# Attention over two context kinds, then a routed expert layer

A Trainium2 kernel in raw Bass, and a series of changes to it. Each change is traced through the code, then its result is given.

The first block runs attention, except the last group's output projection, over four groups of 512 tokens, and part of the routing. Each engine except sync calls `pipeline` with its own step list, where a lead of 0, 1 or 2 says how many groups ahead a step works; rounds -2 and -1 form the prologue, and `setup` functions prepare the weights there. Products with the weights use a high and a low F32R half of each operand, so the scalar engine copies `w_raw` into `w_hi` and `wo_hi`, and the vector engine subtracts to make `w_lo` and `wo_lo`, ordered by `s_centred`, `s_w_hi` and `s_w_lo`. Per-group semaphores in `sems`, some seeded through `AHEAD`, order most other reads and writes of SBUF and PSUM. The second block runs the experts in 24 chunks per group through three slots.

## The inputs

The reference program's inputs, by name, type and shape:

~~~text
x: float32 [32, 64, 256]
ctx_1024: float32 [32, 64, 128]
L0_xattn_Wq: float32 [256, 256]
L0_xattn_bq: float32 [256]
L0_xattn_Wk: float32 [128, 256]
L0_xattn_bk: float32 [256]
L0_xattn_Wv: float32 [128, 256]
L0_xattn_bv: float32 [256]
L0_xattn_Wkv_dca: float32 [128, 512]
L0_xattn_bkv_dca: float32 [512]
L0_xattn_qn_w: float32 [16]
L0_xattn_qn_b: float32 [16]
L0_xattn_kn_w: float32 [16]
L0_xattn_kn_b: float32 [16]
L0_xattn_kn_dca_w: float32 [16]
L0_xattn_kn_dca_b: float32 [16]
L0_xattn_Wo: float32 [256, 256]
L0_xattn_bo: float32 [256]
L0_ffn_gate_weight: float32 [32, 256]
L0_ffn_gate_up_proj: float32 [32, 192, 256]
L0_ffn_down_proj: float32 [32, 256, 96]
L0_ffn_layer_alpha: float32 []
~~~

## The kernel

This version passes the check below. Parts that the changes do not touch are left out, as marked.

~~~python
import numpy as np
import concourse.bass as bass
from concourse import mybir
from concourse.bass import ds
F32 = mybir.dt.float32
F32R = mybir.dt.float32r
ALU = mybir.AluOpType
ACT = mybir.ActivationFunctionType
AX = mybir.AxisListType.X
P = 128
BATCH, SEQ, D = 32, 64, 256
TOKENS = BATCH * SEQ
CTX, DCA = 128, 16
MAIN = SEQ - DCA
HEADS, HD = 16, 16
HC = HEADS // 2
RT = 4
EXPERTS, INTER, TOP_K = 32, 96, 8
TAU = 0.05
LN_EPS, HEAD_EPS = 1e-5, 1e-6
GROUP = 512
GROUPS = TOKENS // GROUP
PAIRS = GROUP // P
KC = D // P
CHUNKS = EXPERTS * INTER // P
SLOTS = 3
CREDIT = 3
LAG = 2
ROUTER_AT = 5
AHEAD_SPLIT = 4
W_Q, B_Q, PART_K = 0, 512, 768
W_KM, W_KD, B_K, PART_V = 768, 1024, 1280, 1536
W_VM, W_VD, B_V, W_O, B_O, W_G, W_END = 1536, 1792, 2048, 2304, 2816, 3072, 3136
C_ID, C_ODD, C_ALL, C_KIND, C_END = 0, 128, 130, 258, 386
PAR_QW, PAR_QB, PAR_K, PAR_ALPHA, PAR_END = 0, 1, 2, 6, 7
def build(nc, x, yT, w_attn, consts, params, w_up, w_down, out, c_dram):
    place = [nc.sbuf_base + (-nc.sbuf_base) % 64]
    top = nc.sbuf_usable_end
    def at(cursor, name, shape, dt=F32):
        size = int(np.prod(shape[1:])) * 4
        t = nc.alloc_sbuf_tensor_at(name, shape, dt, offset=cursor[0])
        cursor[0] += size + (-size) % 32
        assert cursor[0] <= top, (name, cursor[0], top)
        return t
    x2_hi = at(place, "x2_hi", [P, KC, TOKENS], F32R)
    x2_lo = at(place, "x2_lo", [P, KC, TOKENS], F32R)
    x1 = at(place, "x1", [P, GROUPS * PAIRS, D])
# ... lines 48 to 63 left out
    a1 = [place[0]]
    w_hi = at(a1, "w_hi", [P, W_O], F32R)
    w_lo = at(a1, "w_lo", [P, W_O], F32R)
    ones_kind = at(a1, "ones_kind", [P, P], F32R)
    y_raw = at(a1, "y_raw", [P, TOKENS])
# ... lines 69 to 75 left out
    prob = [at(a1, f"prob{i}", [P, HEADS, SEQ]) for i in range(2)]
    w_raw = at(raw_at, "w_raw", [P, W_END])
    assert raw_at[0] <= a1[0]
    v_diag = at(a1, "v_diag", [P, 2 * PAIRS, HC, 2, HD])
# ... lines 80 to 89 left out
    kn = at(both, "kn", [P, PAIRS, D])
    wo_hi = at(both, "wo_hi", [P, W_END - W_O], F32R)
    wo_lo = at(both, "wo_lo", [P, W_END - W_O], F32R)
    ones_all = at(both, "ones_all", [P, P], F32R)
    par = at(both, "par", [P, PAR_END])
# ... lines 95 to 105 left out
    F2 = nc.alloc_psum_tensor("F2", [P, 2, 512], F32)
    M2 = nc.alloc_psum_tensor("M2", [P, 2, 512], F32)
    S4 = nc.alloc_psum_tensor("S4", [P, 4, 512], F32)
    CT = S4[0:EXPERTS, 3, :]
    LATE = S4[:, 2:4, :]
    LAST = GROUPS - 1
    PER = dict(
        x_in=16, var1=1, seed1=1, xn=4, xT=2, x_hi=2, x_lo=2, y_hi=2, y_lo=2, q=2, k=2,
        q_sq=2, k_sq=2, ssq=4, seed2=2, qn=2, kn=2, qT=2, kT=2, qT_sb=2, k_diag=2, v=4, v_diag=4,
        s=4, s_sub=4, s_exp=4, s_rcp=4, prob=4, pT=8, pT_sb=8, ctx=4, c_hi=2, c_lo=2, o=2, res=2, var2=1,
        seed3=1, xn2=4, x2T=2, x2_hi=2, x2_lo=2, logitT=1, logitT_sb=1, logit=1, l_sub=1, l_exp=1, kept=1, comb=1, keep=32,
        dve=0,
    )
    sems = {n: nc.alloc_semaphore(f"s_{n}") for n in PER}
    s_cT, s_c_sb, s_c_out = (nc.alloc_semaphore(n) for n in ("s_cT", "s_c_sb", "s_c_out"))
    s_const, s_y_raw, s_wq, s_w, s_centred, s_w_hi, s_w_lo, s_ones, s_zero_y, s_raw, s_ln, s_hold, s_late_ln, s_late_dve = (
        nc.alloc_semaphore(n) for n in
        ("s_const", "s_y_raw", "s_wq", "s_w", "s_centred", "s_w_hi", "s_w_lo", "s_ones", "s_zero_y", "s_raw", "s_ln",
         "s_hold", "s_late_ln", "s_late_dve"))
    DVE_LINKS = 27
    LN_PER = 4
    AHEAD = dict(v=1, s=1, s_sub=1, ctx=1, res=1, l_sub=1, qT=1, v_diag=1 + 1, prob=1, o=1 + 2, keep=1)
    def per_group(engine, g):
        def wait(name, n):
            assert n > 0 or n + AHEAD[name] > 0
            engine.wait_ge(sems[name], g * PER[name] + n + AHEAD.get(name, 0))
        return wait
    def splits(hi, lo):
        return ((hi, 0), (hi, 1), (lo, 0))
    def pipeline(engine, steps, *chains, setup={}, late=(), between={}):
        for g in (-2, -1):
            for step, lead in steps:
                if g + lead >= 0:
                    step(g + lead)
                    if g == -2 and step in setup:
                        setup[step]()
        before = [c.n for c in chains]
        with engine.Fori(0, GROUPS - 2) as g:
            for c in chains:
                c.base = g * c.per_round
            for step, lead in steps:
                step(g + lead)
            for c, n in zip(chains, before):
                assert c.n - n == c.per_round, (c.n - n)
        for c, n in zip(chains, before):
            c.base, c.n = 0, n + (GROUPS - 2) * c.per_round
        for g in (GROUPS - 2, GROUPS - 1):
            for step, lead in steps:
                if g + lead < GROUPS and not (g == LAST and step in late):
                    step(g + lead)
                for further, group in between.get((g, step), ()):
                    further(group)
    class Chain:
        def __init__(self, engine, sem, per_round):
            self.engine, self.sem, self.per_round, self.n, self.base = engine, sem, per_round, 0, 0
# ... lines 161 to 164 left out
        def need(self, n):
            self.engine.wait_ge(self.sem, self.base + n)
# ... lines 167 to 173 left out
    def tensor_steps(pe, o_banks, x2_banks):
        T = nc.tensor
# ... lines 176 to 179 left out
        def project(dst_banks, bias, w_col, name):
            hi, lo = (wo_hi, wo_lo) if name == "o" else (w_hi, w_lo)
            for j in range(2):
                if name == "o":
# ... lines 184 to 192 left out
        def transposes(wait, name_in, per, src, dst, name_out, free=None):
            for c in range(KC):
                if free:
                    free(c)
                for p in range(PAIRS):
                    if c == 0 and p % per == 0:
                        wait(name_in, p // per + 1)
                    ins = T.transpose(dst[:, c, p * P:(p + 1) * P], src[:, p, c * P:(c + 1) * P], ident)
                ins.then_inc(sems[name_out], 1)
        wait_o = [None]
        def project_o(g):
            wait_o[0] = per_group(pe, g)
            wait_o[0]("s_sub", 4)
            project(o_banks, B_O - W_O, 0, "o")
        def x2_transposes(g):
            transposes(per_group(pe, g), "xn2", 1, kn, x2_banks, "x2T")
        def logits(g):
            wait = per_group(pe, g)
            wait("x2_lo", 2)
            for c in range(KC):
                w = slice(W_G - W_O + c * EXPERTS, W_G - W_O + (c + 1) * EXPERTS)
                ins = split_product(x2_banks[0:EXPERTS, 0, :], (wo_hi[:, w], wo_lo[:, w]),
                                    (f_hi[:, c, :], f_lo[:, c, :]), c == 0, c == KC - 1)
            ins.then_inc(sems["logitT"], 1)
        def logit_transposes(g):
            per_group(pe, g)("logitT_sb", 1)
            pe.sem_inc(s_hold, 1)
# ... lines 220 to 223 left out
        def combined_transposes(g):
            pe.wait_ge(sems["comb"], g + 1)
            if g:
                pe.wait_ge(s_c_sb, g)
            for p in range(PAIRS):
                ins = T.transpose(CT[:, p * P:(p + 1) * P], combined[:, g * PAIRS + p, :], ident)
            ins.then_inc(s_cT, 1)
        return (split_product, project, transposes), (project_o, x2_transposes, logits, logit_transposes, combined_transposes)
    def scalar_steps(act, lns, x2_banks):
        A = nc.scalar
        def seed(src, tmp, dst, scale, eps_col, name):
            lns.link(A.activation(tmp, src, ACT.Ln, scale=scale, bias=eps[:, eps_col:eps_col + 1]))
            A.activation(dst, tmp, ACT.Exp, scale=-0.5).then_inc(sems[name], 1)
        def seed3(g):
            wait = per_group(act, g)
            wait("var2", 1)
            seed(mv[:, 1, :, 1], ln[:, 1, :], rl[:, 1, :], 1.0, 0, "seed3")
        def x2_high(g):
            wait = per_group(act, g)
            for c in range(KC):
                wait("x2T", c + 1)
                A.activation(f_hi[:, c, :], x2_banks[:, c, :], ACT.Copy).then_inc(sems["x2_hi"], 1)
        def copy_logits(g):
            per_group(act, g)("logitT", 1)
            A.activation(experts_major, x2_banks[0:EXPERTS, 0, :], ACT.Copy).then_inc(sems["logitT_sb"], 1)
        def logit_exp(g):
            wait = per_group(act, g)
            wait("l_sub", 1)
            A.activation(rt[:, 0], rt[:, 0], ACT.Exp).then_inc(sems["l_exp"], 1)
        def copy_combined(g, dst):
            act.wait_ge(s_cT, g + 1)
            A.activation(dst, CT, ACT.Copy).then_inc(s_c_sb, 1)
        return seed, (seed3, x2_high, copy_logits, logit_exp), copy_combined
    def vector_steps(dve, chain, o_banks, x2_banks):
        V = nc.vector
# ... lines 259 to 277 left out
        def apply_norm(dst, g, i, wait, var_name, seed_name, out_name):
# ... lines 279 to 281 left out
            for p in range(PAIRS):
                V.tensor_scalar(dst[:, p, :], x1[:, ds(g * PAIRS + p, 1), :].rearrange("p a d -> p (a d)"),
                                mv[:, i, p, 0:1], rl[:, i, p:p + 1], ALU.subtract, ALU.mult)\
                    .then_inc(sems[out_name], 1)
        def residual(g):
            wait = per_group(dve, g)
            for j in range(2):
# ... lines 289 to 293 left out
            moments(g, 1, "var2")
        def norm2(g):
            apply_norm(kn, g, 1, per_group(dve, g), "var2", "seed3", "xn2")
        def x2_low(g):
            wait = per_group(dve, g)
            for c in range(KC):
# ... lines 300 to 302 left out
        L = x2_banks[:, 1, 0:PAIRS * EXPERTS].rearrange("p (a e) -> p a e", e=EXPERTS)
        wide = [P, PAIRS, EXPERTS]
        def col(i):
            return r1[:, i, :].unsqueeze(2).broadcast_to(wide)
        def router_max(g):
            wait = per_group(dve, g)
            wait("logit", 1)
# ... lines 310 to 313 left out
        alpha = par[:, PAR_ALPHA:PAR_ALPHA + 1]
        def router_keep(g):
            per_group(dve, g)("l_exp", 1)
            V.tensor_copy(combined[:, ds(g * PAIRS, PAIRS), :], rt[:, 0]).then_inc(sems["kept"], 1)
        def of_group(g):
            return combined[:, g * PAIRS:(g + 1) * PAIRS, :]
        def router_top(g):
# ... lines 321 to 333 left out
            all_w = chain.mark(V.tensor_tensor(weight, e, col(1), ALU.mult))
            chain.need(in_top)
            in_top = chain.mark(V.tensor_scalar(scaled, top_w, alpha, None, ALU.mult))
            chain.need(all_w)
            V.tensor_scalar(active, weight, alpha, TAU, ALU.mult, ALU.is_ge)
            chain.need(in_top)
        def router_fallback(g):
            e = of_group(g)
            lk(V.tensor_reduce(r1[:, 2, :], scaled, axis=AX, op=ALU.max))
            in_top = chain.mark(V.tensor_tensor(is_max, scaled, r1[:, 2, :].unsqueeze(2)
                                                .broadcast_to([P, PAIRS, TOP_K]), ALU.is_equal))
            V.tensor_scalar(r1[:, 3, :], r1[:, 2, :], TAU, None, ALU.is_lt)
            chain.need(in_top)
            in_top = chain.mark(V.tensor_tensor(is_max, is_max, top, ALU.mult))
            V.scalar_tensor_tensor(active, marked, 0.0, active, ALU.is_lt, ALU.mult)
            chain.need(in_top)
            lk(V.tensor_reduce(candidate[:, :, 0:1], is_max, axis=AX, op=ALU.max))
            hold()
# ... lines 352 to 354 left out
        def router_weights(g):
# ... lines 356 to 361 left out
            V.tensor_tensor(of_group(g), active, col(4), ALU.mult).then_inc(sems["comb"], 1)
        return (newton, moments, apply_norm), (residual, norm2, x2_low, router_max, router_keep, router_top, router_fallback, router_weights)
    with nc.Block() as block:
        @block.sync
        def _(sp):
            for name, n in AHEAD.items():
                sp.sem_inc(sems[name], n)
            sp.dma_start(x1[:, 0:PAIRS, :], x[:, 0:PAIRS, :]).then_inc(sems["x_in"], 16)
            sp.dma_start(con[:], consts).then_inc(s_const, 16)
            sp.dma_start(par[:], params).then_inc(s_const, 16)
            sp.dma_start(y_raw[:], yT).then_inc(s_y_raw, 16)
            for g in range(1, GROUPS):
                sp.wait_ge(sems["x_in"], 16 * g)
                sp.dma_start(x1[:, g * PAIRS:(g + 1) * PAIRS, :], x[:, g * PAIRS:(g + 1) * PAIRS, :])\
                    .then_inc(sems["x_in"], 16)
            for i in range(4):
                n = CHUNKS // 4
                sp.dma_start(up_raw[:, i * n:(i + 1) * n], w_up[:, i * n:(i + 1) * n]).then_inc(s_raw, 16)
            with sp.Fori(0, LAST) as g:
                keep_x2(sp, g)
            sp.wait_ge(s_c_sb, 1)
            sp.dma_start(c_dram[:, 0:GROUP], c_first).then_inc(s_c_out, 16)
            sp.wait_ge(sems["keep"], 32 * LAST + AHEAD["keep"])
        kinds = ((0, MAIN), (MAIN, SEQ))
        @block.gpsimd
        def _(pool):
            G = nc.gpsimd
            G.memset(v_diag[:], 0.0)
            for t in (*y_hi, *y_lo):
                last = G.memset(t[:].bitcast(F32), 0.0)
            last.then_inc(s_zero_y, 1)
            pool.wait_ge(s_zero_y, 1)
            pool.wait_ge(s_y_raw, 16)
            def context_low(g):
                wait = per_group(pool, g)
                y = y_raw[:, ds(g * GROUP, GROUP)].rearrange("p (a b s) -> p a b s", b=2, s=SEQ)
                for i, (a, b) in enumerate(kinds):
                    wait("y_hi", i + 1)
                    for t, n in ((0, 2), (2, 1)):
                        ins = G.tensor_tensor(y_lo[i][:, :, t:t + n, a:b], y[:, :, 0:n, a:b],
                                              y_hi[i][:, :, t:t + n, a:b].bitcast(F32), ALU.subtract)
                    ins.then_inc(sems["y_lo"], 1)
            def normalise(p):
                def step(g):
                    wait = per_group(pool, g)
                    wait("s_rcp", p + 1)
                    for i, (a, b) in enumerate(kinds):
                        t = prob[p % 2][:, :, a:b]
                        ins = G.tensor_tensor(t, t, sm[:, p % 2, i, :].unsqueeze(2).broadcast_to([P, HEADS, b - a]),
                                              ALU.mult)
                    ins.then_inc(sems["prob"], 1)
                return step
            pipeline(pool, [(context_low, 1), (normalise(2), 0), (normalise(3), 0), (normalise(0), 1),
                            (normalise(1), 1)])
        @block.scalar
        def _(act):
            A = nc.scalar
            act.dma_start(w_raw[:, 0:PART_K], w_attn[:, 0:PART_K]).then_inc(s_wq, 16)
            act.dma_start(w_raw[:, PART_K:], w_attn[:, PART_K:]).then_inc(s_w, 16)
            A.preload_act_table_set("natural_log_exp_and_others")
            act.wait_ge(s_const, 32)
            A.activation(ones_all[:], con[:, C_ALL:C_ALL + P], ACT.Copy).then_inc(s_ones, 1)
            A.activation(ones_kind[:], con[:, C_KIND:C_KIND + P], ACT.Copy).then_inc(s_ones, 1)
            def weights_high():
                act.wait_ge(s_centred, 1)
                A.activation(w_hi[:, 0:PART_K], w_raw[:, 0:PART_K], ACT.Copy).then_inc(s_w_hi, 1)
                act.wait_ge(s_w, 16)
                A.activation(w_hi[:, PART_V:], w_raw[:, PART_V:W_O], ACT.Copy)
                A.activation(wo_hi[:], w_raw[:, W_O:], ACT.Copy).then_inc(s_w_hi, 1)
                act.wait_ge(s_centred, 2)
                A.activation(w_hi[:, PART_K:PART_V], w_raw[:, PART_K:PART_V], ACT.Copy).then_inc(s_w_hi, 1)
                act.wait_ge(s_y_raw, 16)
                act.wait_ge(s_zero_y, 1)
            lns = Chain(act, s_ln, 4)
            seed, late, copy_combined = scalar_steps(act, lns, M2)
            seed3, x2_high, copy_logits, logit_exp = late
            def context_high(g):
                wait = per_group(act, g)
                y = y_raw[:, ds(g * GROUP, GROUP)].rearrange("p (a b s) -> p a b s", b=2, s=SEQ)
                wait("v", 0)
                for i, (a, b) in enumerate(kinds):
                    for t, n in ((0, 2), (2, 1)):
                        ins = A.activation(y_hi[i][:, :, t:t + n, a:b], y[:, :, 0:n, a:b], ACT.Copy)
                    ins.then_inc(sems["y_hi"], 1)
            def seed1(g):
                wait = per_group(act, g)
                wait("var1", 1)
                seed(mv[:, 0, :, 1], ln[:, 0, :], rl[:, 0, :], 1.0, 0, "seed1")
            def x_high(g):
                wait = per_group(act, g)
                wait("o", -2)
                for c in range(KC):
                    wait("xT", c + 1)
                    A.activation(f_hi[:, c, :], F2[:, c, :], ACT.Copy).then_inc(sems["x_hi"], 1)
            def squares(i):
                def step(g):
                    wait = per_group(act, g)
                    name = "qk"[i]
                    for j in range(2):
                        wait(name, j + 1)
                        if i:
                            wait("ssq", j + 1)
                        A.activation(sq[j][:], F2[:, j, :], ACT.Square).then_inc(sems[name + "_sq"], 1)
                return step
            def seed2(i):
                def step(g):
                    wait = per_group(act, g)
                    wait("ssq", 2 * i + 2)
                    seed(ss[:, i, :], nw[:, 0, :], rs[:, i, :], 1.0 / HD, 1, "seed2")
                return step
# ... lines 472 to 488 left out
            def diagonal_v(p):
                def step(g):
                    wait = per_group(act, g)
                    wait("v", p + 1)
                    wait("ctx", 0)
                    v = F2[:, p % 2, :].rearrange("p (t h e d) -> p t h e d", t=2, e=2, d=HD)
                    A.activation(v_diag[0:SEQ, 2 * p:2 * p + 2, :, 0, :], v[0:SEQ, :, :, 0, :], ACT.Copy)
                    A.activation(v_diag[SEQ:P, 2 * p, :, 1, :], v[SEQ:P, 1, :, 1, :], ACT.Copy)
                    A.activation(v_diag[SEQ:P, 2 * p + 1, :, 1, :], v[SEQ:P, 0, :, 1, :], ACT.Copy).then_inc(sems["v_diag"], 1)
                return step
            def exps(p):
                def step(g):
                    wait = per_group(act, g)
                    wait("s_sub", p + 1)
                    t = prob[p % 2][:].rearrange("p h s -> p (h s)")
                    A.activation(t, t, ACT.Exp, scale=HD ** -0.5).then_inc(sems["s_exp"], 1)
                return step
            def copy_pT(p, j):
                def step(g):
                    wait = per_group(act, g)
                    wait("ctx", max(p - 1, 0))
                    wait("pT", 2 * p + j + 1)
                    A.activation(pT[p % 2][:, 4 * j:4 * j + 4, :].rearrange("p a b -> p (a b)"),
                                 M2[:, 0, :], ACT.Copy).then_inc(sems["pT_sb"], 1)
                return step
            def ctx_high(j):
                def step(g):
                    wait = per_group(act, g)
                    wait("ctx", 2 * j + 2)
                    wait("keep", 0)
                    A.activation(f_hi[:, :, j * 256:(j + 1) * 256].rearrange("p c (a t) -> p a c t", t=P),
                                 M2[:, 1, :].rearrange("p (a c t) -> p a c t", c=KC, t=P), ACT.Copy)\
                        .then_inc(sems["c_hi"], 1)
                return step
            pipeline(act, [
                (squares(0), 1), (copy_pT(0, 0), 0), (copy_pT(0, 1), 0), (seed2(0), 1), (copy_pT(1, 0), 0),
                (context_high, 1), (exps(2), 0), (copy_pT(1, 1), 0), (queries, 1), (ctx_high(0), 0),
                (exps(3), 0), (squares(1), 1), (copy_pT(2, 0), 0), (seed2(1), 1), (copy_pT(2, 1), 0),
                (copy_pT(3, 0), 0), (copy_pT(3, 1), 0), (ctx_high(1), 0), (seed1, 2), (keys, 1), (diagonal_v(0), 1), (diagonal_v(1), 1), (diagonal_v(2), 1), (diagonal_v(3), 1),
                (seed3, 0), (x_high, 2), (exps(0), 1), (x2_high, 0), (copy_logits, 0), (logit_exp, 0), (exps(1), 1)], lns, setup={x_high: weights_high}, late=late)
            copy_combined(0, c_first)
        @block.vector
        def _(dve):
            V = nc.vector
            chain = Chain(dve, sems["dve"], DVE_LINKS)
            lk = chain.link
            (newton, moments, apply_norm), late = vector_steps(dve, chain, S4, M2)
            residual, norm2, x2_low, router_max, router_keep, *router = late
            V.memset(r8[:, 4], -3.0)
            V.memset(eps[:, 0:1], LN_EPS)
            V.memset(eps[:, 1:2], HEAD_EPS)
            dve.wait_ge(s_zero_y, 1)
            def centre(a, b):
                n = (b - a) // HD
                v = w_raw[:, a:b].rearrange("p (h d) -> p h d", d=HD)
                mean = ss[:, 0, 0:n]
                lk(V.tensor_reduce(mean, v, axis=AX, op=ALU.add))
                lk(V.tensor_scalar(mean, mean, 1.0 / HD, None, ALU.mult))
                V.tensor_tensor(v, v, mean.unsqueeze(2).broadcast_to([P, n, HD]), ALU.subtract).then_inc(s_centred, 1)
            def weights_low(hi, lo, a, b, made, bias, base=0):
                dve.wait_ge(s_w_hi, made)
                t, c = slice(a - base, b - base), slice(bias - base, bias - base + D)
                lk(V.tensor_tensor(lo[:, t], w_raw[:, a:b], hi[:, t].bitcast(F32), ALU.subtract))
                for r in (32, 96):
                    ins = V.tensor_copy(hi[r:r + 1, c], lo[r:r + 1, c])
                ins.then_inc(s_w_lo, 1)
            def centre_queries():
                dve.wait_ge(s_wq, 16)
                centre(0, PART_K)
            def prepare_weights():
                weights_low(w_hi, w_lo, 0, PART_K, 1, B_Q)
                dve.wait_ge(s_const, 32)
                for e in range(2):
                    V.tensor_scalar(par_k[:, e, :], par[:, PAR_K:PAR_K + 4], con[:, C_ODD + e:C_ODD + e + 1], None,
                                    ALU.mult)
                dve.wait_ge(s_w, 16)
                dve.wait_ge(s_centred, 1)
                centre(PART_K, PART_V)
                weights_low(w_hi, w_lo, PART_V, W_O, 2, B_V)
                weights_low(wo_hi, wo_lo, W_O, W_END, 2, B_O, W_O)
                weights_low(w_hi, w_lo, PART_K, PART_V, 3, B_K)
            def norm1(g):
                wait = per_group(dve, g)
                wait("x_in", 16)
                moments(g, 0, "var1")
            def norm1_apply(g):
                wait = per_group(dve, g)
                wait("qT", 0)
                apply_norm(xn, g, 0, wait, "var1", "seed1", "xn")
            def x_low(c):
                def step(g):
                    wait = per_group(dve, g)
                    wait("x_hi", c + 1)
                    V.tensor_tensor(f_lo[:, c, :], F2[:, c, :], f_hi[:, c, :].bitcast(F32), ALU.subtract)\
                        .then_inc(sems["x_lo"], 1)
                return step
            def square_sums(i):
                def step(g):
                    wait = per_group(dve, g)
                    for j in range(2):
                        wait("qk"[i] + "_sq", j + 1)
                        V.tensor_reduce(ss[:, i, j * 32:(j + 1) * 32], sq[j][:].rearrange("p (h d) -> p h d", d=HD),
                                        axis=AX, op=ALU.add).then_inc(sems["ssq"], 1)
                return step
            def head_norm(i):
                dst, name = ((xn, "qn"), (kn, "kn"))[i]
                def step(g):
                    wait = per_group(dve, g)
                    wait("seed2", i + 1)
                    newton(ss[:, i, :], 1.0 / HD, HEAD_EPS, rs[:, i, :], PAIRS * HEADS)
                    for j in range(2):
                        V.tensor_tensor(dst[:, 2 * j:2 * j + 2, :].rearrange("p a (h d) -> p (a h) d", d=HD),
                                        F2[:, j, :].rearrange("p (h d) -> p h d", d=HD),
                                        rs[:, i, 32 * j:32 * j + 32].unsqueeze(2).broadcast_to([P, 32, HD]), ALU.mult)\
                            .then_inc(sems[name], 1)
                return step
            def keys_read(g):
                per_group(dve, g)("kT", 2)
            def subtract_max(p):
                def step(g):
                    wait = per_group(dve, g)
                    wait("s", p + 1)
                    wait("pT", 2 * (p - 1)) if p >= 2 else None
                    wait("s_sub", max(p - 1, 0))
                    S = S4[:, :, 0:256].rearrange("p r (h s) -> p r h s", s=SEQ)
                    four = prob[p % 2][:].rearrange("p (r h) s -> p r h s", r=RT)
                    for i, (a, b) in enumerate(kinds):
                        ins = V.tensor_reduce(mx[:, p % 2, i, :].rearrange("p (r h) -> p r h", r=RT), S[:, :, :, a:b],
                                              axis=AX, op=ALU.max)
                    lk(ins)
                    for i, (a, b) in enumerate(kinds):
                        m = mx[:, p % 2, i, :].rearrange("p (r h) -> p r h", r=RT).unsqueeze(3)
                        ins = V.tensor_tensor(four[:, :, :, a:b], S[:, :, :, a:b],
                                              m.broadcast_to([P, RT, HEADS // RT, b - a]), ALU.subtract)
                    ins.then_inc(sems["s_sub"], 1)
                return step
            def sums(p):
                def step(g):
                    wait = per_group(dve, g)
                    wait("s_exp", p + 1)
                    wait("prob", max(p - 1, 0))
                    for i, (a, b) in enumerate(kinds):
                        ins = V.tensor_reduce(sm[:, p % 2, i, :], prob[p % 2][:, :, a:b], axis=AX, op=ALU.add)
                    lk(ins)
                    V.reciprocal(sm[:, p % 2], sm[:, p % 2]).then_inc(sems["s_rcp"], 1)
                return step
            def ctx_low(j):
                def step(g):
                    wait = per_group(dve, g)
                    wait("c_hi", j + 1)
                    V.tensor_tensor(f_lo[:, :, j * 256:(j + 1) * 256].rearrange("p c (a t) -> p a c t", t=P),
                                    M2[:, 1, :].rearrange("p (a c t) -> p a c t", c=KC, t=P),
                                    f_hi[:, :, j * 256:(j + 1) * 256].bitcast(F32)
                                    .rearrange("p c (a t) -> p a c t", t=P),
                                    ALU.subtract).then_inc(sems["c_lo"], 1)
                return step
            x_low1 = x_low(1)
            sums_3 = sums(3)
            between = {(LAST, sums_3): [(step, 0) for step in router]}
            pipeline(dve, [(square_sums(0), 1), (subtract_max(2), 0), (head_norm(0), 1), (subtract_max(3), 0), (sums(2), 0), (ctx_low(0), 0), (sums_3, 0), (square_sums(1), 1), (norm1, 2), (head_norm(1), 1), (ctx_low(1), 0), (norm1_apply, 2), (residual, 0), (x_low(0), 2), (keys_read, 1), (norm2, 0), (x_low1, 2), (subtract_max(0), 1), (sums(0), 1), (x2_low, 0), (subtract_max(1), 1), (router_max, 0), (router_keep, 0), (sums(1), 1)], chain, setup={norm1_apply: centre_queries, x_low1: prepare_weights},
                late=late, between=between)
        @block.tensor
        def _(pe):
            T = nc.tensor
            pe.wait_ge(s_const, 32)
            (split_product, project, transposes), late = tensor_steps(pe, S4, M2)
            project_o, x2_transposes, logits, logit_transposes, combined_transposes = late
            def query_weights():
                pe.wait_ge(s_ones, 2)
                pe.wait_ge(s_w_lo, 1)
            def other_weights():
                pe.wait_ge(s_w_lo, 4)
            def x_transposes(g):
                wait = per_group(pe, g)
                transposes(wait, "xn", 1, xn, F2, "xT", lambda c: wait("v_diag", c - 1))
            def project_q(g):
                wait = per_group(pe, g)
                wait("x_lo", 2)
                project(F2, B_Q, W_Q, "q")
            def q_transposes(g):
                transposes(per_group(pe, g), "qn", 2, xn, F2, "qT")
            def context(dst, rows, bias, cols):
                T.matmul(dst, ones_kind[:], w_hi[:, bias:bias + D], start=True, stop=False)
                for i, w in enumerate(cols):
                    ins = split_product(dst, (rows(y_hi[i]), rows(y_lo[i])),
                                        (w_hi[:, w:w + D], w_lo[:, w:w + D]), False, i == 1)
                return ins
            def project_k(g):
                wait = per_group(pe, g)
                wait("y_lo", 2)
                for j in range(2):
                    wait("qT_sb", j + 1)
                    for p in (2 * j, 2 * j + 1):
                        ins = context(F2[:, j, (p % 2) * D:(p % 2 + 1) * D],
                                      lambda t: t[:, p, 0:2, :].rearrange("p a s -> p (a s)"), B_K, (W_KM, W_KD))
                    ins.then_inc(sems["k"], 1)
            def k_transposes(g):
                transposes(per_group(pe, g), "kn", 2, kn, F2, "kT")
            def project_v(p):
                def step(g):
                    wait = per_group(pe, g)
                    if p < 2:
                        wait("k_diag", p + 1)
                    else:
                        wait("v_diag", p - 1)
                    for b in range(2):
                        ins = context(F2[:, p % 2, b * D:(b + 1) * D],
                                      lambda t: t[:, p, b:b + 2, :].rearrange("p a s -> p (a s)"), B_V, (W_VM, W_VD))
                    ins.then_inc(sems["v"], 1)
                return step
            def scores(p):
                def step(g):
                    wait = per_group(pe, g)
                    if p == 0:
                        wait("k_diag", 2)
                        wait("qT_sb", 2)
                        wait("res", 0)
                    else:
                        wait("s_sub", p)
                    for c in range(KC):
                        for b in range(2):
                            for r in range(RT):
                                t = p * P + b * SEQ
                                f = slice(32 * r, 32 * r + 32)
                                ins = T.matmul(S4[b * SEQ:(b + 1) * SEQ, r, c * P:(c + 1) * P], qT[f, c, t:t + SEQ],
                                               k_diag[f, c, 2 * p + b, :, :].rearrange("p e s -> p (e s)"),
                                               start=True, stop=True)
                    ins.then_inc(sems["s"], 1)
                return step
            def p_transposes(p, j):
                def step(g):
                    wait = per_group(pe, g)
                    if j == 0:
                        wait("prob", p + 1)
                    if p == 0 and j == 0:
                        wait("l_sub", 0)
                    else:
                        wait("pT_sb", 2 * p + j)
                    flat = prob[p % 2][:].rearrange("p h s -> p (h s)")
                    for i in range(4):
                        n = 4 * j + i
                        ins = T.transpose(M2[:, 0, i * P:(i + 1) * P], flat[:, n * P:(n + 1) * P], ident)
                    ins.then_inc(sems["pT"], 1)
                return step
            def attend(p):
                def step(g):
                    wait = per_group(pe, g)
                    if p == 0:
                        wait("v_diag", 4)
                    if p == 2:
                        wait("c_lo", 1)
                    wait("pT_sb", 2 * p + 2)
                    for b in range(2):
                        for n in range(HC):
                            r, c = n // KC, n % KC
                            col = ((p % 2) * KC + c) * P + b * SEQ
                            ins = T.matmul(M2[32 * r:32 * r + 32, 1, col:col + SEQ],
                                           v_diag[:, 2 * p + b, RT * c + r].rearrange("p e d -> p (e d)"),
                                           pT[p % 2][:, n, b * SEQ:(b + 1) * SEQ], start=True, stop=True)
                    ins.then_inc(sems["ctx"], 1)
                return step
            pipeline(pe, [
                (p_transposes(0, 0), 0), (scores(2), 0), (p_transposes(0, 1), 0), (p_transposes(1, 0), 0),
                (attend(0), 0), (p_transposes(1, 1), 0), (scores(3), 0), (q_transposes, 1), (attend(1), 0),
                (project_k, 1), (p_transposes(2, 0), 0), (p_transposes(2, 1), 0), (p_transposes(3, 0), 0),
                (attend(2), 0), (p_transposes(3, 1), 0), (attend(3), 0), (k_transposes, 1), (project_o, 0),
                (project_v(0), 1), (project_v(1), 1), (project_v(2), 1), (project_v(3), 1),
                (x_transposes, 2), (scores(0), 1), (project_q, 2), (x2_transposes, 0), (scores(1), 1),
                (logits, 0), (logit_transposes, 0)], setup={x_transposes: query_weights, project_q: other_weights}, late=late)
            pe.wait_ge(sems["s_sub"], 4 * GROUPS + AHEAD["s_sub"])
            combined_transposes(0)
    made = ("gate", "up", "silu", "scaled", "h", "h_hi", "h_lo", "down", "dn_hi", "dn_lo")
    ev = {n: nc.alloc_semaphore(f"e_{n}") for n in made}
    s_cb = [nc.alloc_semaphore(f"e_cb{i}") for i in range(SLOTS)]
    s_dn = [nc.alloc_semaphore(f"e_dn{i}") for i in range(SLOTS)]
    s_split, s_split_lo, s_acc_sb, s_yT, s_y, s_out = (nc.alloc_semaphore(f"e_{n}") for n in
                                                      ("split", "split_lo", "acc_sb", "yT", "y", "out"))
    G8 = [F2[:, 0, :], F2[:, 1, :]]
    U8 = [M2[:, 0, :], M2[:, 1, :]]
    ACC, YT = S4[:, 0:2, :], S4[:, 2:4, :]
    def waits(engine):
        def wait(name, g, j, back=0):
            engine.wait_ge(ev[name], g * CHUNKS + j + (1 + CREDIT - back))
        return wait
    with nc.Block() as block2:
        @block2.sync
        def _(sp):
            for sem in (s_acc_sb, s_yT, s_y, s_out):
                sp.sem_inc(sem, 1)
            def loads(g):
                sp.wait_ge(s_c_out, g * 16 + 16)
                sp.sem_inc(s_hold, 1)
                def triple(m):
                    for r in range(SLOTS):
                        c = g * CHUNKS + m * SLOTS + r
                        sp.wait_ge(ev["scaled"], c + (1 + CREDIT - SLOTS))
                        cut = (96, 64, 32)[r]
                        for e, a, b in ((r, 0, cut), (r + 1, cut, P)):
                            src = c_dram[ds(m * 4 + e, 1), ds(g * GROUP, GROUP)].broadcast_to([b - a, GROUP])
                            sp.dma_start(cb[r][a:b, :], src).then_inc(s_cb[r], 16)
                        sp.wait_ge(ev["dn_lo"], c + (1 + CREDIT - SLOTS))
                        sp.dma_start(dn_raw[r][:], w_down[ds(m * SLOTS + r, 1), :, :].rearrange("a p d -> (a p) d"))\
                            .then_inc(s_dn[r], 16)
                with sp.Fori(0, CHUNKS // SLOTS) as m:
                    triple(m)
            loads(0)
            with sp.Fori(1, GROUPS) as g:
                loads(g)
            sp.wait_ge(s_out, 16 * GROUPS + 1)
        def run(engine, body, finish, late={}):
            def chunks(g, first):
                for j in range(CHUNKS):
                    body(g, j, g * (CHUNKS // SLOTS) + (j // SLOTS + 1), first)
                    for step, group in (late.get(j, ()) if first else ()):
                        step(group)
                    if not first and j in (LAG - 1, LAG, LAG + 2):
                        finish(g - 1, j, False)
            chunks(0, True)
# ... lines 807 to 811 left out
        def _(pool):
            G = nc.gpsimd
            wait = waits(pool)
            for name in ("scaled", "dn_lo"):
                pool.sem_inc(ev[name], CREDIT)
            def body(g, j, fills, first):
                r = j % SLOTS
                wait("silu", g, j)
                pool.wait_ge(s_cb[r], fills * 32)
                G.tensor_tensor(hid[r][:], hid[r][:], cb[r][:], ALU.mult).then_inc(ev["scaled"], 1)
                wait("dn_hi", g, j)
                wait("down", g, j, SLOTS)
                G.tensor_tensor(dn_lo[r][:], dn_raw[r][:], dn_hi[r][:].bitcast(F32), ALU.subtract)\
                    .then_inc(ev["dn_lo"], 1)
            run(pool, body, lambda g, j, last: None)
        @block2.scalar
        def _(act):
            A = nc.scalar
# ... lines 830 to 833 left out
            def split_high(j):
                if j < CHUNKS:
                    A.activation(up_hi[:, j].rearrange("p k g f -> p (k g f)"),
                                 up_raw[:, j].rearrange("p k g f -> p (k g f)"), ACT.Copy).then_inc(s_split, 1)
            for j in range(AHEAD_SPLIT):
                split_high(j)
            _, (seed3, x2_high, copy_logits, logit_exp), copy_combined = scalar_steps(act, Chain(act, s_late_ln, 1), LATE)
            seed3(LAST)
            act.wait_ge(s_c_out, 16)
            A.preload_act_table_set("silu_and_others")
            def body(g, j, fills, first):
                r = j % SLOTS
                wait("down", g, j, SLOTS)
                act.wait_ge(s_dn[r], fills * 16)
                A.activation(dn_hi[r][:], dn_raw[r][:], ACT.Copy).then_inc(ev["dn_hi"], 1)
                wait("gate", g, j)
                wait("h_lo", g, j, SLOTS)
                A.activation(hid[r][:], G8[j % 2], ACT.Silu).then_inc(ev["silu"], 1)
                wait("h", g, j)
                wait("down", g, j, 2)
                A.activation(h_hi[j % 2][:], hid[r][:], ACT.Copy).then_inc(ev["h_hi"], 1)
                if first:
                    split_high(j + AHEAD_SPLIT)
            def finish(g, j, last):
                if j == LAG - 1:
                    wait("down", g, CHUNKS - 1)
                    act.wait_ge(s_yT, g * 2 + 1)
                    A.activation(acc_sb[:, 0, :], ACC[:, 0, :], ACT.Copy).then_inc(s_acc_sb, 1)
                if j == LAG + 2:
                    act.wait_ge(s_y, g * 2 + 3)
# ... lines 864 to 875 left out
        def _(dve):
            V = nc.vector
# ... lines 878 to 923 left out
        def _(pe):
            T = nc.tensor
# ... lines 926 to 978 left out
def kernel(**inputs):
# ... lines 980 to 982 left out
    def rows(t, n):
        return t.reshape(n, P, -1).transpose(1, 0, 2).reshape(P, -1)
# ... lines 985 to 1004 left out
    for i, n in enumerate(("qn_w", "qn_b", "kn_w", "kn_b", "kn_dca_w", "kn_dca_b")):
        params[:, i] = np.tile(a[n], HC)
# ... lines 1007 to 1016 left out
    aps = {n: nc.dram_tensor(n, t.shape, F32, kind="ExternalInput").ap() for n, t in arrays.items()}
    out = nc.dram_tensor("out", (TOKENS, D), F32, kind="ExternalOutput").ap()
    c_dram = nc.dram_tensor("c_dram", (EXPERTS, TOKENS), F32, kind="Internal").ap()
# ... lines 1020 to 1024 left out
~~~

## The check

Each version is built for the chip and then run in the instruction-level simulator with its race detector on. The run must end, and the outputs must be finite and agree with the reference within bounds. A version can fail by a data race (a PSUM bank conflict among them), a semaphore race, a deadlock, NaN or inf, wrong values, a read of memory that it has not written, or a refusal by the build. The simulator fills memory that was never written with NaN and refuses most reads of bytes that still belong to an earlier tile.

## Change 1, to the kernel above

This one passes the check and is taken as given; later changes start from it.

~~~diff
--- before.py
+++ after.py
@@ -137,7 +137,7 @@
             for step, lead in steps:
                 if g + lead >= 0:
                     step(g + lead)
-                    if g == -2 and step in setup:
+                    if g + lead == 0 and step in setup:
                         setup[step]()
         before = [c.n for c in chains]
         with engine.Fori(0, GROUPS - 2) as g:
@@ -422,14 +422,15 @@
             act.wait_ge(s_const, 32)
             A.activation(ones_all[:], con[:, C_ALL:C_ALL + P], ACT.Copy).then_inc(s_ones, 1)
             A.activation(ones_kind[:], con[:, C_KIND:C_KIND + P], ACT.Copy).then_inc(s_ones, 1)
+            def raw_weights_read():
+                act.wait_ge(s_w_lo, 4)
             def weights_high():
                 act.wait_ge(s_centred, 1)
                 A.activation(w_hi[:, 0:PART_K], w_raw[:, 0:PART_K], ACT.Copy).then_inc(s_w_hi, 1)
-                act.wait_ge(s_w, 16)
+                act.wait_ge(s_centred, 2)
+                A.activation(w_hi[:, PART_K:PART_V], w_raw[:, PART_K:PART_V], ACT.Copy).then_inc(s_w_hi, 1)
                 A.activation(w_hi[:, PART_V:], w_raw[:, PART_V:W_O], ACT.Copy)
                 A.activation(wo_hi[:], w_raw[:, W_O:], ACT.Copy).then_inc(s_w_hi, 1)
-                act.wait_ge(s_centred, 2)
-                A.activation(w_hi[:, PART_K:PART_V], w_raw[:, PART_K:PART_V], ACT.Copy).then_inc(s_w_hi, 1)
                 act.wait_ge(s_y_raw, 16)
                 act.wait_ge(s_zero_y, 1)
             lns = Chain(act, s_ln, 4)
@@ -564,9 +565,10 @@
                 dve.wait_ge(s_w, 16)
                 dve.wait_ge(s_centred, 1)
                 centre(PART_K, PART_V)
-                weights_low(w_hi, w_lo, PART_V, W_O, 2, B_V)
-                weights_low(wo_hi, wo_lo, W_O, W_END, 2, B_O, W_O)
-                weights_low(w_hi, w_lo, PART_K, PART_V, 3, B_K)
+                weights_low(w_hi, w_lo, PART_K, PART_V, 2, B_K)
+            def prepare_further_weights():
+                weights_low(w_hi, w_lo, PART_V, W_O, 3, B_V)
+                weights_low(wo_hi, wo_lo, W_O, W_END, 3, B_O, W_O)
             def norm1(g):
                 wait = per_group(dve, g)
                 wait("x_in", 16)
@@ -642,10 +644,11 @@
                                     .rearrange("p c (a t) -> p a c t", t=P),
                                     ALU.subtract).then_inc(sems["c_lo"], 1)
                 return step
-            x_low1 = x_low(1)
+            x_low1, head_norm_q = x_low(1), head_norm(0)
             sums_3 = sums(3)
             between = {(LAST, sums_3): [(step, 0) for step in router]}
-            pipeline(dve, [(square_sums(0), 1), (subtract_max(2), 0), (head_norm(0), 1), (subtract_max(3), 0), (sums(2), 0), (ctx_low(0), 0), (sums_3, 0), (square_sums(1), 1), (norm1, 2), (head_norm(1), 1), (ctx_low(1), 0), (norm1_apply, 2), (residual, 0), (x_low(0), 2), (keys_read, 1), (norm2, 0), (x_low1, 2), (subtract_max(0), 1), (sums(0), 1), (x2_low, 0), (subtract_max(1), 1), (router_max, 0), (router_keep, 0), (sums(1), 1)], chain, setup={norm1_apply: centre_queries, x_low1: prepare_weights},
+            pipeline(dve, [(square_sums(0), 1), (subtract_max(2), 0), (head_norm_q, 1), (subtract_max(3), 0), (sums(2), 0), (ctx_low(0), 0), (sums_3, 0), (square_sums(1), 1), (norm1, 2), (head_norm(1), 1), (ctx_low(1), 0), (norm1_apply, 2), (residual, 0), (x_low(0), 2), (keys_read, 1), (norm2, 0), (x_low1, 2), (subtract_max(0), 1), (sums(0), 1), (x2_low, 0), (subtract_max(1), 1), (router_max, 0), (router_keep, 0), (sums(1), 1)], chain, setup={norm1_apply: centre_queries, x_low1: prepare_weights,
+                              head_norm_q: prepare_further_weights},
                 late=late, between=between)
         @block.tensor
         def _(pe):
@@ -754,7 +757,7 @@
                 (attend(2), 0), (p_transposes(3, 1), 0), (attend(3), 0), (k_transposes, 1), (project_o, 0),
                 (project_v(0), 1), (project_v(1), 1), (project_v(2), 1), (project_v(3), 1),
                 (x_transposes, 2), (scores(0), 1), (project_q, 2), (x2_transposes, 0), (scores(1), 1),
-                (logits, 0), (logit_transposes, 0)], setup={x_transposes: query_weights, project_q: other_weights}, late=late)
+                (logits, 0), (logit_transposes, 0)], setup={x_transposes: query_weights, q_transposes: other_weights}, late=late)
             pe.wait_ge(sems["s_sub"], 4 * GROUPS + AHEAD["s_sub"])
             combined_transposes(0)
     made = ("gate", "up", "silu", "scaled", "h", "h_hi", "h_lo", "down", "dn_hi", "dn_lo")
~~~

## Change 2, on top of change 1

~~~diff
--- before.py
+++ after.py
@@ -422,15 +422,14 @@
             act.wait_ge(s_const, 32)
             A.activation(ones_all[:], con[:, C_ALL:C_ALL + P], ACT.Copy).then_inc(s_ones, 1)
             A.activation(ones_kind[:], con[:, C_KIND:C_KIND + P], ACT.Copy).then_inc(s_ones, 1)
-            def raw_weights_read():
-                act.wait_ge(s_w_lo, 4)
             def weights_high():
                 act.wait_ge(s_centred, 1)
                 A.activation(w_hi[:, 0:PART_K], w_raw[:, 0:PART_K], ACT.Copy).then_inc(s_w_hi, 1)
+                act.wait_ge(s_w, 16)
+                A.activation(w_hi[:, PART_V:], w_raw[:, PART_V:W_O], ACT.Copy)
+                A.activation(wo_hi[:], w_raw[:, W_O:], ACT.Copy).then_inc(s_w_hi, 1)
                 act.wait_ge(s_centred, 2)
                 A.activation(w_hi[:, PART_K:PART_V], w_raw[:, PART_K:PART_V], ACT.Copy).then_inc(s_w_hi, 1)
-                A.activation(w_hi[:, PART_V:], w_raw[:, PART_V:W_O], ACT.Copy)
-                A.activation(wo_hi[:], w_raw[:, W_O:], ACT.Copy).then_inc(s_w_hi, 1)
                 act.wait_ge(s_y_raw, 16)
                 act.wait_ge(s_zero_y, 1)
             lns = Chain(act, s_ln, 4)
~~~

It deletes the unused `raw_weights_read` and makes `weights_high` copy the value and output columns before the key columns, with a wait on `s_w` first. Two things are to be checked: whether the `s_w_hi` count awaited by each `weights_low` call implies that its columns of `w_hi` or `wo_hi` are written, and whether the `s_w` and `s_centred` waits cover every `w_raw` column copied.

`weights_high` now raises `s_w_hi` to 1 after columns 0 to 767 of `w_hi`, to 2 after columns 1536 to 2303 and `wo_hi`, and to 3 after the key columns 768 to 1535. The vector engine still calls `weights_low(w_hi, w_lo, PART_K, PART_V, 2, B_K)`, and the value and output calls at 3. The calls at 1 and 3 are covered. For the key call, count 2 says nothing about columns 768 to 1535.

The key copy waits for `s_centred` at 2, which the last subtraction of `centre(PART_K, PART_V)` supplies, directly before the key call. If `s_w_hi` is already 2, the read follows that subtraction with no further wait, while the copy can only start then. Otherwise the `wo_hi` copy releases the read, and the key copy stands behind it. In the first case `lk(V.tensor_tensor(lo[:, t], w_raw[:, a:b], hi[:, t].bitcast(F32), ALU.subtract))` reads unwritten `w_hi` columns; in the second nothing orders that read after the key copy.

For `w_raw`, `s_w` at 16 covers the DMA of columns 768 to 3135, and `s_centred` at 1 and 2 covers the centred query and key columns. Those waits suffice; the read of `w_hi` does not hold.

Verdict: it reads memory that it has not written, or goes out of bounds.

Result: the version read memory that it had not written, or went out of bounds.

~~~text
RuntimeError: Attempt to read data for sbuf tensor w_hi_77 (id: 34) accessed memory that's uninitialized
~~~

## Change 3, on top of change 1

~~~diff
--- before.py
+++ after.py
@@ -526,7 +526,7 @@
                 (context_high, 1), (exps(2), 0), (copy_pT(1, 1), 0), (queries, 1), (ctx_high(0), 0),
                 (exps(3), 0), (squares(1), 1), (copy_pT(2, 0), 0), (seed2(1), 1), (copy_pT(2, 1), 0),
                 (copy_pT(3, 0), 0), (copy_pT(3, 1), 0), (ctx_high(1), 0), (seed1, 2), (keys, 1), (diagonal_v(0), 1), (diagonal_v(1), 1), (diagonal_v(2), 1), (diagonal_v(3), 1),
-                (seed3, 0), (x_high, 2), (exps(0), 1), (x2_high, 0), (copy_logits, 0), (logit_exp, 0), (exps(1), 1)], lns, setup={x_high: weights_high}, late=late)
+                (seed3, 0), (x_high, 2), (exps(0), 1), (x2_high, 0), (copy_logits, 0), (logit_exp, 0), (exps(1), 1)], lns, setup={x_high: weights_high, context_high: raw_weights_read}, late=late)
             copy_combined(0, c_first)
         @block.vector
         def _(dve):
@@ -565,10 +565,10 @@
                 dve.wait_ge(s_w, 16)
                 dve.wait_ge(s_centred, 1)
                 centre(PART_K, PART_V)
-                weights_low(w_hi, w_lo, PART_K, PART_V, 2, B_K)
             def prepare_further_weights():
-                weights_low(w_hi, w_lo, PART_V, W_O, 3, B_V)
-                weights_low(wo_hi, wo_lo, W_O, W_END, 3, B_O, W_O)
+                weights_low(w_hi, w_lo, PART_K, PART_V, 3, B_K)
+                weights_low(w_hi, w_lo, PART_V, W_O, 2, B_V)
+                weights_low(wo_hi, wo_lo, W_O, W_END, 2, B_O, W_O)
             def norm1(g):
                 wait = per_group(dve, g)
                 wait("x_in", 16)
~~~

It hooks `raw_weights_read` to `context_high` and moves the key columns' `weights_low` into `prepare_further_weights`, with new `s_w_hi` counts. Two things are to be checked: whether the three `weights_low` calls, in their order, read `w_hi` and `wo_hi` only after those columns are written, and whether `prepare_further_weights` can bring `s_w_lo` to 4 without needing anything the scalar engine issues after `raw_weights_read`.

`weights_high` raises `s_w_hi` to 1 after the query columns, to 2 after the key columns 768 to 1535, and to 3 after `w_hi[:, PART_V:]` and `wo_hi`. `prepare_further_weights` first calls the key columns with 3, then value and output with 2. Once the wait for 3 has passed, every copy is done, so the later waits for 2 are met and read written columns. With the query call these make `s_w_lo` 4.

`raw_weights_read` runs after `context_high` of group 0, in round -1. Earlier on the scalar engine stand `seed1`, `x_high` and `weights_high` in round -2, then `squares(0)` and `seed2(0)`. The vector engine's path needs `q_sq` at 2, `seed2` at 1 and `s_w_hi` at 3, all from those steps. `context_high` waits for `v` at 0 + 0 + 1, which `AHEAD` seeds.

The tensor engine supplies `q` through `project_q` in round -2, before `other_weights`, which follows `q_transposes` in round -1. So `s_w_lo` reaches 4, both waits open, and `queries` starts only after `w_raw` has been read.

Verdict: it passes the check.

Result: the version passed the check.

## Change 4, on top of change 1

~~~diff
--- before.py
+++ after.py
@@ -526,7 +526,7 @@
                 (context_high, 1), (exps(2), 0), (copy_pT(1, 1), 0), (queries, 1), (ctx_high(0), 0),
                 (exps(3), 0), (squares(1), 1), (copy_pT(2, 0), 0), (seed2(1), 1), (copy_pT(2, 1), 0),
                 (copy_pT(3, 0), 0), (copy_pT(3, 1), 0), (ctx_high(1), 0), (seed1, 2), (keys, 1), (diagonal_v(0), 1), (diagonal_v(1), 1), (diagonal_v(2), 1), (diagonal_v(3), 1),
-                (seed3, 0), (x_high, 2), (exps(0), 1), (x2_high, 0), (copy_logits, 0), (logit_exp, 0), (exps(1), 1)], lns, setup={x_high: weights_high}, late=late)
+                (seed3, 0), (x_high, 2), (exps(0), 1), (x2_high, 0), (copy_logits, 0), (logit_exp, 0), (exps(1), 1)], lns, setup={x_high: weights_high, context_high: raw_weights_read}, late=late)
             copy_combined(0, c_first)
         @block.vector
         def _(dve):
@@ -644,11 +644,10 @@
                                     .rearrange("p c (a t) -> p a c t", t=P),
                                     ALU.subtract).then_inc(sems["c_lo"], 1)
                 return step
-            x_low1, head_norm_q = x_low(1), head_norm(0)
+            x_low1 = x_low(1)
             sums_3 = sums(3)
             between = {(LAST, sums_3): [(step, 0) for step in router]}
-            pipeline(dve, [(square_sums(0), 1), (subtract_max(2), 0), (head_norm_q, 1), (subtract_max(3), 0), (sums(2), 0), (ctx_low(0), 0), (sums_3, 0), (square_sums(1), 1), (norm1, 2), (head_norm(1), 1), (ctx_low(1), 0), (norm1_apply, 2), (residual, 0), (x_low(0), 2), (keys_read, 1), (norm2, 0), (x_low1, 2), (subtract_max(0), 1), (sums(0), 1), (x2_low, 0), (subtract_max(1), 1), (router_max, 0), (router_keep, 0), (sums(1), 1)], chain, setup={norm1_apply: centre_queries, x_low1: prepare_weights,
-                              head_norm_q: prepare_further_weights},
+            pipeline(dve, [(square_sums(0), 1), (subtract_max(2), 0), (head_norm(0), 1), (subtract_max(3), 0), (sums(2), 0), (ctx_low(0), 0), (sums_3, 0), (square_sums(1), 1), (norm1, 2), (head_norm(1), 1), (ctx_low(1), 0), (norm1_apply, 2), (residual, 0), (x_low(0), 2), (keys_read, 1), (norm2, 0), (x_low1, 2), (subtract_max(0), 1), (sums(0), 1), (x2_low, 0), (subtract_max(1), 1), (router_max, 0), (router_keep, 0), (sums(1), 1)], chain, setup={norm1_apply: centre_queries, x_low1: prepare_weights},
                 late=late, between=between)
         @block.tensor
         def _(pe):
~~~

It hooks `raw_weights_read` to `context_high` on the scalar engine and drops `head_norm_q` and its `prepare_further_weights` entry from the vector engine's `pipeline` call. Two things are to be checked: whether the `weights_low` calls that run raise `s_w_lo` to the 4 awaited by `raw_weights_read` and `other_weights`, and whether `w_lo` and `wo_lo` are written in every column the tensor engine reads.

`s_w_lo` is raised once per `weights_low` call. `prepare_weights` holds two calls, for the query columns at `s_w_hi` 1 and the key columns at 2. The value and output calls sit in `prepare_further_weights`, which no `setup` dictionary names any longer. The count stops at 2.

In round -1 the scalar engine issues `squares(0)`, `seed2(0)` and `context_high` for group 0, then `raw_weights_read` waits for 4 with 2 present. The tensor engine issues `q_transposes`, then `other_weights` waits for the same 4. The vector engine passes `head_norm(0)` and reaches `square_sums(1)`, which waits for `k_sq` at 1. That needs `squares(1)`, behind the scalar wait, and `k` from `project_k`, behind the tensor wait. All three engines stand still, and the vector engine has no further `weights_low` call to issue.

As to the columns, `w_lo` from 1536 to 2303 and all of `wo_lo` are never written. `project_v` and `project_o` would read them, but both come after `other_weights` on the tensor engine, so the stop is met first.

Verdict: it deadlocks.

Result: the version deadlocked.

~~~text
DeadlockException: Deadlock detected!
simulate(): machine quiescent with 11 timeline(s) still parked — deadlock:
  The program has branches, so an instruction said to be still to come may never run.
  Core 0: ACT is stuck at I-313 (EventSemaphore, just before kernel.py:478): s_w_lo (Sem159) is 2 and must be >= 4. Everything found on this core that adds to it has run; DVE I-791 (TensorCopy, kernel.py:554) is the last in program order.
  Core 0: PE is stuck at I-1508 (EventSemaphore, just before kernel.py:673): s_w_lo (Sem159) is 2 and must be >= 4. Everything found on this core that adds to it has run; DVE I-791 (TensorCopy, kernel.py:554) is the last in program order.
[cut]
~~~

## Change 5, on top of change 1

~~~diff
--- before.py
+++ after.py
@@ -526,7 +526,7 @@
                 (context_high, 1), (exps(2), 0), (copy_pT(1, 1), 0), (queries, 1), (ctx_high(0), 0),
                 (exps(3), 0), (squares(1), 1), (copy_pT(2, 0), 0), (seed2(1), 1), (copy_pT(2, 1), 0),
                 (copy_pT(3, 0), 0), (copy_pT(3, 1), 0), (ctx_high(1), 0), (seed1, 2), (keys, 1), (diagonal_v(0), 1), (diagonal_v(1), 1), (diagonal_v(2), 1), (diagonal_v(3), 1),
-                (seed3, 0), (x_high, 2), (exps(0), 1), (x2_high, 0), (copy_logits, 0), (logit_exp, 0), (exps(1), 1)], lns, setup={x_high: weights_high}, late=late)
+                (seed3, 0), (x_high, 2), (exps(0), 1), (x2_high, 0), (copy_logits, 0), (logit_exp, 0), (exps(1), 1)], lns, setup={x_high: weights_high, context_high: raw_weights_read}, late=late)
             copy_combined(0, c_first)
         @block.vector
         def _(dve):
@@ -757,7 +757,7 @@
                 (attend(2), 0), (p_transposes(3, 1), 0), (attend(3), 0), (k_transposes, 1), (project_o, 0),
                 (project_v(0), 1), (project_v(1), 1), (project_v(2), 1), (project_v(3), 1),
                 (x_transposes, 2), (scores(0), 1), (project_q, 2), (x2_transposes, 0), (scores(1), 1),
-                (logits, 0), (logit_transposes, 0)], setup={x_transposes: query_weights, q_transposes: other_weights}, late=late)
+                (logits, 0), (logit_transposes, 0)], setup={x_transposes: query_weights, project_q: other_weights}, late=late)
             pe.wait_ge(sems["s_sub"], 4 * GROUPS + AHEAD["s_sub"])
             combined_transposes(0)
     made = ("gate", "up", "silu", "scaled", "h", "h_hi", "h_lo", "down", "dn_hi", "dn_lo")
~~~

It hooks `raw_weights_read` to `context_high` on the scalar engine and moves the tensor engine's `other_weights` wait from after `q_transposes` to after `project_q`. Two things are to be checked: whether the vector engine can reach `prepare_further_weights` without tensor work issued after the `other_weights` wait, and whether `seed2(0)` and all else it needs from the scalar engine precede `raw_weights_read`.

In round -2 the tensor engine issues `x_transposes`, the `query_weights` waits, `project_q`, and then `other_weights`, which waits for `s_w_lo` at 4. `x_low(0)` and `x_low1` need `x_hi`, which rests on `xT`; `square_sums(0)` needs `q_sq`, which rests on `q`. Both `xT` and `q` come from steps before that wait. `query_weights` needs `s_w_lo` at 1, given by the first call in `prepare_weights`, which needs no `q`. The vector engine thus reaches `prepare_further_weights` in round -1 with no later tensor work.

On the scalar engine round -2 issues `seed1`, `x_high` and `weights_high`, which brings `s_w_hi` to 3; its wait for `s_centred` at 2 is met by `prepare_weights`. Round -1 issues `squares(0)`, `seed2(0)`, `context_high`, then `raw_weights_read`. `context_high` waits for `v` at 1, seeded by `AHEAD`.

`head_norm_q` needs `seed2` at 1, and the value and output calls need 3, all issued earlier. Query and key calls give 2, these two give 4, so both engines proceed, and `queries` follows the reads of `w_raw`.

Verdict: it passes the check.

Result: the version passed the check.
